# Spread stage: the Pool engine's row scatter reorganised into two parts, with a new scratch tile

A Trainium2 kernel in raw Bass, reviewed for correctness before it was run.

## The reference

~~~python
import numpy as np
import jax
import jax.numpy as jnp
def _softmax(x, axis=-1):
    return jax.nn.softmax(x, axis=axis)
def _gelu(x):
    return jax.nn.gelu(x, approximate=True)
def _silu(x):
    return jax.nn.silu(x)
def _sigmoid(x):
    return jax.nn.sigmoid(x)
def _layernorm(x, axis=-1, eps=1e-05):
    m = jnp.mean(x, axis=axis, keepdims=True)
    v = jnp.var(x, axis=axis, keepdims=True)
    return (x - m) / jnp.sqrt(v + eps)
def _scatter_add(tgt, idx, src, axis=0):
    return tgt.at[idx].add(src)
def _segment_sum(src, seg, n):
    return jax.ops.segment_sum(src, seg, n)
kernel_name = 'mk_gnn_resnorm_d2_gnn_r8_538fb1'
def setup_inputs(seed: int=0):
    np.random.seed(seed)
    _w = jnp.asarray
    def _rec_inputs():
        import jax
        import jax.numpy as jnp
        _gk = jax.random.key(seed)
        x = -0.0005121 + 1.001 * jax.random.normal(jax.random.fold_in(_gk, 1), (6250, 64), jnp.float32)
        _s = jax.random.randint(jax.random.fold_in(_gk, 2), (100000,), 0, 6250, jnp.int32)
        _d = jax.random.randint(jax.random.fold_in(_gk, 3), (100000,), 0, 6250, jnp.int32)
        _loop = jnp.arange(6250, dtype=jnp.int32)
        src = jnp.concatenate([_s, _d, _loop])
        dst = jnp.concatenate([_d, _s, _loop])
        _o = jnp.argsort(dst, stable=True)
        src = src[_o]
        dst = dst[_o]
        edge_attr_64 = -5.3897e-05 + 0.999841 * jax.random.normal(jax.random.fold_in(_gk, 11), (206250, 64), jnp.float32)
        return (x, src, dst, edge_attr_64)
    x, src, dst, edge_attr_64 = _rec_inputs()
    def _L0_gnn_setup():
        import jax, jax.numpy as jnp
        import numpy as np
        N_NODES = 6250
        N_EDGES = 50000
        DIM = 64
        HEADS = 4
        BN_EPS = 1e-05
        def glorot(key, shape, fan_in, fan_out):
            std = np.sqrt(6.0 / (fan_in + fan_out))
            return jax.random.uniform(key, shape, jnp.float32, -std, std)
        def segment_softmax(a, seg, num_segments):
            m = jax.ops.segment_max(a, seg, num_segments=num_segments)
            e = jnp.exp(a - m[seg])
            s = jax.ops.segment_sum(e, seg, num_segments=num_segments)
            return e / (s[seg] + 1e-16)
        key = jax.random.key(seed)
        ks = jax.random.split(key, 6)
        x = jax.random.normal(ks[0], (N_NODES, DIM), jnp.float32)
        edge_attr = jax.random.normal(ks[1], (N_EDGES, DIM), jnp.float32)
        edge_index = jax.random.randint(ks[2], (2, N_EDGES), 0, N_NODES, jnp.int64)
        W = glorot(ks[3], (2 * DIM, HEADS * DIM), 2 * DIM, HEADS * DIM)
        att = glorot(ks[4], (1, HEADS, 2 * DIM), 2 * DIM, 1)
        bias = jnp.zeros((DIM,), jnp.float32)
        bn_gamma = jnp.ones((HEADS,), jnp.float32)
        bn_beta = jnp.zeros((HEADS,), jnp.float32)
        return {'x': x, 'edge_attr': edge_attr, 'W': W, 'att': att, 'bias': bias, 'bn_gamma': bn_gamma, 'bn_beta': bn_beta, 'edge_index': edge_index}
    _L0_gnn_all = _L0_gnn_setup()
    _L0_gnn_in = {k: v for k, v in _L0_gnn_all.items() if k in ('W', 'att', 'bias', 'bn_gamma', 'bn_beta')}
    del _L0_gnn_all
    def _L1_gnn_setup():
        import jax, jax.numpy as jnp
        import numpy as np
        N_NODES = 12500
        def gcn_conv(x, src, dst, W, b):
            n = x.shape[0]
            h = x @ W
            ones = jnp.ones(src.shape[0], dtype=x.dtype)
            deg = jax.ops.segment_sum(ones, dst, num_segments=n)
            dinv = jnp.where(deg > 0, jax.lax.rsqrt(deg), 0.0)
            norm = dinv[src] * dinv[dst]
            msgs = h[src] * norm[:, None]
            out = jax.ops.segment_sum(msgs, dst, num_segments=n)
            return out + b
        key = jax.random.key(seed)
        ks = jax.random.split(key, 4)
        d = 64
        n_edges = 156250
        x = jax.random.normal(ks[0], (N_NODES, d), dtype=jnp.float32)
        edge_index = jax.random.randint(ks[1], (2, n_edges), 0, N_NODES, dtype=jnp.int64)
        W1 = jax.random.normal(ks[2], (d, d), dtype=jnp.float32) / np.sqrt(d)
        b1 = jnp.zeros((d,), dtype=jnp.float32)
        W2 = jax.random.normal(ks[3], (d, d), dtype=jnp.float32) / np.sqrt(d)
        b2 = jnp.zeros((d,), dtype=jnp.float32)
        return {'x': x, 'edge_index': edge_index, 'W1': W1, 'b1': b1, 'W2': W2, 'b2': b2}
    _L1_gnn_all = _L1_gnn_setup()
    _L1_gnn_in = {k: v for k, v in _L1_gnn_all.items() if k in ('W1', 'b1', 'W2', 'b2')}
    del _L1_gnn_all
    return {'x': x, 'src': src, 'dst': dst, 'edge_attr_64': edge_attr_64, 'L0_gnn_W': _L0_gnn_in['W'], 'L0_gnn_att': _L0_gnn_in['att'], 'L0_gnn_bias': _L0_gnn_in['bias'], 'L0_gnn_bn_gamma': _L0_gnn_in['bn_gamma'], 'L0_gnn_bn_beta': _L0_gnn_in['bn_beta'], 'L1_gnn_W1': _L1_gnn_in['W1'], 'L1_gnn_b1': _L1_gnn_in['b1'], 'L1_gnn_W2': _L1_gnn_in['W2'], 'L1_gnn_b2': _L1_gnn_in['b2']}
def reference(x, src, dst, edge_attr_64, L0_gnn_W, L0_gnn_att, L0_gnn_bias, L0_gnn_bn_gamma, L0_gnn_bn_beta, L1_gnn_W1, L1_gnn_b1, L1_gnn_W2, L1_gnn_b2):
    import jax
    import jax.numpy as jnp
    def _L0_gnn_ref(x, edge_attr, W, att, bias, bn_gamma, bn_beta, edge_index):
        import jax, jax.numpy as jnp
        import numpy as np
        N_NODES = 6250
        N_EDGES = 50000
        DIM = 64
        HEADS = 4
        BN_EPS = 1e-05
        def glorot(key, shape, fan_in, fan_out):
            std = np.sqrt(6.0 / (fan_in + fan_out))
            return jax.random.uniform(key, shape, jnp.float32, -std, std)
        def segment_softmax(a, seg, num_segments):
            m = jax.ops.segment_max(a, seg, num_segments=num_segments)
            e = jnp.exp(a - m[seg])
            s = jax.ops.segment_sum(e, seg, num_segments=num_segments)
            return e / (s[seg] + 1e-16)
        act = jax.nn.softplus
        i, j = (edge_index[0], edge_index[1])
        x_i = x[i]
        x_j = x[j]
        out_i = act(jnp.concatenate([x_i, edge_attr], -1) @ W).reshape(-1, HEADS, DIM)
        out_j = act(jnp.concatenate([x_j, edge_attr], -1) @ W).reshape(-1, HEADS, DIM)
        alpha = act((jnp.concatenate([out_i, out_j], -1) * att).sum(-1))
        mu = alpha.mean(0)
        var = alpha.var(0)
        alpha = (alpha - mu) * jax.lax.rsqrt(var + BN_EPS) * bn_gamma + bn_beta
        alpha = act(alpha)
        alpha = segment_softmax(alpha, i, N_NODES)
        msg = out_j * alpha[:, :, None]
        aggr = jax.ops.segment_sum(msg, i, num_segments=N_NODES)
        out = aggr.mean(1) + bias
        return out
    def _L1_gnn_ref(x, edge_index, W1, b1, W2, b2):
        import jax, jax.numpy as jnp
        import numpy as np
        N_NODES = 12500
        def gcn_conv(x, src, dst, W, b):
            n = x.shape[0]
            h = x @ W
            ones = jnp.ones(src.shape[0], dtype=x.dtype)
            deg = jax.ops.segment_sum(ones, dst, num_segments=n)
            dinv = jnp.where(deg > 0, jax.lax.rsqrt(deg), 0.0)
            norm = dinv[src] * dinv[dst]
            msgs = h[src] * norm[:, None]
            out = jax.ops.segment_sum(msgs, dst, num_segments=n)
            return out + b
        n = x.shape[0]
        loop = jnp.arange(n, dtype=edge_index.dtype)
        src = jnp.concatenate([edge_index[0], loop])
        dst = jnp.concatenate([edge_index[1], loop])
        h = gcn_conv(x, src, dst, W1, b1)
        h = gcn_conv(h, src, dst, W2, b2)
        return jax.nn.relu(h)
    edge_index = jnp.stack([src, dst])
    x = _layernorm(x + _L0_gnn_ref(x, edge_attr_64, L0_gnn_W, L0_gnn_att, L0_gnn_bias, L0_gnn_bn_gamma, L0_gnn_bn_beta, edge_index), axis=-1)
    x = _layernorm(x + _L1_gnn_ref(x, edge_index, L1_gnn_W1, L1_gnn_b1, L1_gnn_W2, L1_gnn_b2), axis=-1)
    return x
_drawn_inputs = setup_inputs
def setup_inputs(seed=0):
    import zlib
    import numpy as np
    out = dict(_drawn_inputs(seed))
    spreads = {'L0_gnn_bias': (0.0, 0.1),
     'L0_gnn_bn_gamma': (1.0, 0.6),
     'L0_gnn_bn_beta': (0.0, 0.8),
     'L1_gnn_b1': (0.0, 0.1),
     'L1_gnn_b2': (0.0, 0.1)}
    factors = {}
    for name, (base, spread) in spreads.items():
        noise = np.random.default_rng([zlib.crc32(name.encode()), seed]).standard_normal(out[name].shape)
        drawn = base * np.exp(spread * noise) if base else spread * noise
        out[name] = jnp.asarray(drawn.astype(out[name].dtype))
    for name, factor in factors.items():
        out[name] = (out[name] * factor).astype(out[name].dtype)
    return out
~~~

## The kernel before

This version passed the check below.

Parts that the change does not touch are left out, as marked.

~~~python
import concourse.bass as bass
from concourse import mybir
from contextlib import ExitStack
fp32 = mybir.dt.float32
bf16 = mybir.dt.bfloat16
i32 = mybir.dt.int32
ALU = mybir.AluOpType
ACT = mybir.ActivationFunctionType
AX = mybir.AxisListType
P = 128
D = 64
H = 4
C = H * D
K = 8
UT = 2
BU = 6
PRE = 3
BC = 7
GD = 8
GB = P // GD
GT = 3
REL = 12
WIN = 42
PARTS = 3
RW = C + D + 2
NR_BUF = 4
GQ = GB // NR_BUF
CODE = 1024
EXACT = 256
RANGE = 60.0
fp16 = mybir.dt.float16
CAP_SP = 20.0
EXP_CAP = 4.0e8
BN_EPS = 1e-5
LN_EPS = 1e-5
# ... lines 36 to 64 left out
def span(a, w):
    return slice(a, a + w) if isinstance(a, int) else bass.ds(a, w)
def wait(eng, semaphore, value):
    if not isinstance(value, int) or value > 0:
# ... lines 69 to 102 left out
def gnn_kernel(nc, x, src, dst, ea, W, att, bias, gamma, beta, W1, b1, W2, b2, out):
    z = Sizes(x.shape[0], src.shape[0])
    NB, HB = z.NB, z.HB
# ... lines 106 to 111 left out
    def sb(ctx, name, shape, dt):
        return ctx.enter_context(nc.sbuf_tensor(own(name), shape, dt))
    def ps(ctx, name, shape, dt):
        return ctx.enter_context(nc.psum_tensor(own(name), shape, dt))
    def sem(ctx, name):
# ... lines 117 to 119 left out
        stages[ctx].append(nc.alloc_semaphore(own(name)))
# ... lines 121 to 124 left out
    with top:
        m = {"x_in": x}
        m["rows"] = [nc.dram_tensor(f"rows{h}", (P * n, RW), fp32).ap() for h, n in enumerate(z.TTR)]
        m["rows_d"] = nc.dram_tensor("rows_d", (P * z.TTD, 2), fp32).ap()
        m["ptab"] = nc.dram_tensor("ptab", (HB * P * PARTS, C), bf16).ap()
        m["dlow"] = nc.dram_tensor("dlow", (P, z.NG * K), bf16).ap()
        m["blk"] = nc.dram_tensor("blk", (3, P * z.UC), i32).ap()
        m["pairs"] = nc.dram_tensor("pairs", (z.NG * P * K + GT * P, 2), fp32).ap()
        m["adj"] = nc.dram_tensor("adj", (NB, P, NB * P), bf16).ap()
        m["gtab"] = [nc.dram_tensor(f"gtab{n}", (NB * P, D), fp32).ap() for n in range(2)]
# ... lines 135 to 199 left out
def key_stage(nc, z, m, sb, ps, sem, x, src, dst):
    NB, HB, NG, T = z.NB, z.HB, z.NG, z.NG * K
    with ExitStack() as ctx:
# ... lines 203 to 282 left out
        def _(eng):
            eng.wait_ge(cleared, 4)
            load_keys(eng, key[:, 0, :], src, 0)
            load_keys(eng, key[:, 1, :], dst, 0)
            rows = dst[0:rows_flat * T].rearrange("(p t) -> p t", t=T)
            tail = dst[rows_flat * T:z.E].rearrange("(o t) -> o t", o=1)
            eng.dma_start(flat[0:rows_flat, 0:T], rows).then_inc(loaded, 16)
            eng.dma_start(flat[rows_flat:rows_flat + 1, 0:tail_flat], tail).then_inc(loaded, 16)
            with nc.allow_non_contiguous_dma(reason="one number of each row"):
                eng.dma_start(flat[0:rows_flat - 1, T:T + 1], rows[1:rows_flat, 0:1]).then_inc(loaded, 16)
                eng.dma_start(flat[rows_flat - 1:rows_flat, T:T + 1], tail[:, 0:1]).then_inc(loaded, 16)
            whole = z.N // P
# ... lines 295 to 341 left out
        def _(eng):
# ... lines 343 to 445 left out
            for h, (a, b) in enumerate(((0, cut), (cut, T))):
                for n in range(HB):
# ... lines 448 to 450 left out
                    eng.wait_ge(v, c.n)
            eng.sem_inc(tallied, 1)
            eng.wait_ge(counted, 1)
            eng.tensor_copy(cnt[:, :, :].rearrange("p n h -> p (n h)"), psc[:, 0:2 * HB]).then_inc(v, c.up() and 1)
# ... lines 455 to 488 left out
        def _(eng):
# ... lines 490 to 497 left out
            eng.wait_ge(step_used[(REL - 1) % 2], REL // 2)
            eng.sem_inc(starts_summed, 1)
            eng.wait_ge(ends_ready, 2)
            for n in range(2):
# ... lines 502 to 506 left out
def tally_stage(nc, z, m, sb, ps, sem):
    HB, NG = z.HB, z.NG
    with ExitStack() as ctx:
# ... lines 510 to 537 left out
            c = Count()
            def done(ins):
                ins.then_inc(v, c.up() and 1)
                eng.wait_ge(v, c.n)
            def one_hots(i):
                for j in range(2):
                    wait(eng, oh_used[j], i)
                    eng.tensor_tensor(oh[j][:, :].rearrange("p (k h) -> p k h", h=HB),
                                      m["io50"][:, None, :].to_broadcast([P, K, HB]),
                                      m["hi_dst"][:, span((2 * i + j) * K, K)][:, :, None].to_broadcast([P, K, HB]),
                                      ALU.is_equal).then_inc(oh_ready[j], 1)
            rounds(eng, NG // 2, one_hots)
            eng.wait_ge(counted, 1)
            done(eng.tensor_reduce(cnt[:, :], psc[:, 0:K * HB].rearrange("p (k h) -> p h k", h=HB), AX.X, ALU.add))
            done(eng.tensor_scalar(cnti[:, :], cnt[:, :], float(P * UT - 1), None, ALU.add))
            done(eng.tensor_scalar(cnti[:, :], cnti[:, :], 8, None, ALU.arith_shift_right))
            done(eng.tensor_copy(uni[:, :], cnti[:, :]))
            done(eng.tensor_tensor_scan(incl[:, :], m["onesf"][:, 0:HB], uni[:, :], 0.0, ALU.mult, ALU.add))
            done(eng.tensor_tensor(cnt[:, :], incl[:, :], uni[:, :], ALU.subtract))
            done(eng.tensor_scalar(m["base"][:, 2, :], cnt[:, :], float(P * UT), None, ALU.mult))
            eng.wait_ge(made, 1)
            done(eng.tensor_tensor(cmp[:, :, :], uidx[:, :, None].to_broadcast([P, z.UC, HB]),
                                   incl[:, None, :].to_broadcast([P, z.UC, HB]), ALU.is_ge))
            done(eng.tensor_reduce(blkf[:, :], cmp[:, :, :], AX.X, ALU.add))
            eng.tensor_scalar(blki[:, :], blkf[:, :], float(z.NB), None, ALU.min).then_inc(blk_ready, 1)
        @block.tensor
        def _(eng):
            def counts(i, first=False, last=False):
                for j in range(2):
                    eng.wait_ge(oh_ready[j], i + 1)
                    eng.matmul(psc[:, 0:K * HB], m["onesb"][:, :], oh[j][:, :], start=(first and j == 0),
                               stop=(last and j == 1), skip_group_check=True).then_inc(oh_used[j], 1)
            counts(0, first=True)
            with eng.Fori(1, NG // 2 - 1) as i:
                counts(i)
            counts(NG // 2 - 1, last=True)
            eng.wait_ge(oh_used[1], NG // 2)
            eng.sem_inc(counted, 1)
def spread_stage(nc, z, m, sb, ps, sem, ea):
    NB, HB, NG = z.NB, z.HB, z.NG
    PW = PARTS * WIN
    LO, DST = C + D, C + D + 1
    with ExitStack() as ctx:
        rows = [sb(ctx, f"rowS{s}", [P, K, RW], fp32) for s in range(NR_BUF)]
        idx = [sb(ctx, f"idx{s}", [P, K], i32) for s in range(NR_BUF)]
        oh = [sb(ctx, f"ohr{j}", [P, K + 1, HB], bf16) for j in range(2)]
        ranks = sb(ctx, "ranks", [P, K, HB], fp32)
        posf = sb(ctx, "posf", [P, K], fp32)
        posi = sb(ctx, "posi", [P, K], i32)
        lane = sb(ctx, "lane", [P, K], i32)
        tile = sb(ctx, "tile", [P, K], i32)
        eaS = [sb(ctx, f"eaS{j}", [P, K, D], fp32) for j in range(2)]
        eaT = [sb(ctx, f"eaT{j}", [P, K // 2, P], fp32) for j in range(2)]
        low = [sb(ctx, f"low{j}", [P, K * P], bf16) for j in range(2)]
        ohT = [sb(ctx, f"ohT{j}", [P, P, K], bf16) for j in range(2)]
        win = [sb(ctx, f"win{j}", [P, C], bf16) for j in range(2)]
        lg = [sb(ctx, f"lgS{h}", [P, 2, 2 * C], fp32) for h in range(2)]
        pair = [sb(ctx, f"pairS{q}", [P, GT, 2], fp32) for q in range(GQ)]
        code = [sb(ctx, f"code{r}", [P, GT], fp32) for r in range(2)]
        one_s = [sb(ctx, f"one_s{r}", [P, GT, P], bf16) for r in range(2)]
        one_c = [sb(ctx, f"one_c{r}", [P, GT, z.GC], bf16) for r in range(2)]
        cnts = [sb(ctx, f"cnts{u}", [P, NB, GB, GD], bf16) for u in range(2)]
        turned = ps(ctx, "turnedS", [P, K // 2, P], fp32)
        pre = [ps(ctx, f"preS{h}", [P, 2, 2 * C], fp32) for h in range(2)]
        psr = ps(ctx, "psr", [P, 512], fp32)
        psa = [ps(ctx, f"psa{r}", [P, 512], fp32) for r in range(2)]
        cleared, v, begun = sem(ctx, "ohpad"), sem(ctx, "v_spread"), sem(ctx, "scatter_begun")
        ea_in = [sem(ctx, f"ea_in{j}") for j in range(2)]
        ea_kept = sem(ctx, "ea_kept")
        sent = [sem(ctx, f"sent{s}") for s in range(NR_BUF)]
        low_in = [sem(ctx, f"low_in{j}") for j in range(2)]
        win_in = [sem(ctx, f"win_in{j}") for j in range(2)]
        pair_in, cols_made, built, copied = ([sem(ctx, f"{n}{q}") for q in range(GQ)] for n in (
            "pair_in", "cols_made", "built", "copied"))
        oh_ready, ohT_made, ranked, summed, idx_ready, turned_ready, evacuated = (sem(ctx, n) for n in (
            "oh_ready", "ohT_made", "ranked", "summed", "idx_ready", "turned_ready", "evacuated"))
        pre_ready, exp_done, out_ready = ([sem(ctx, f"{n}S{h}") for h in range(2)] for n in (
            "pre_ready", "exp_done", "out_ready"))
        code_ready = sem(ctx, "code_ready")
        deg_ready = sem(ctx, "deg_ready")
        stored = [sem(ctx, f"adj_stored{u}") for u in range(2)]
        block = ctx.enter_context(nc.Block())
        full, tail = z.rem // K, z.rem % K
        ea_g = ea[0:(NG - 1) * P * K, :].rearrange("(g p k) d -> g p k d", p=P, k=K)
        last = ea[(NG - 1) * P * K:z.E, :]
        low_g = m["dlow"].rearrange("p t -> (p t)").rearrange("(g o e) -> g o e", o=1, e=P * K)
        def step(b, s):
            return NR_BUF * b + s
        def later(b, s, d):
            return b + (s + d) // NR_BUF, (s + d) % NR_BUF
        def ea_landed(b, s):
# ... lines 629 to 647 left out
        def _(eng):
            def load_ea(b, s):
# ... lines 650 to 660 left out
                else:
                    a = ea_g[t] if isinstance(t, int) else ea_g[bass.ds(t, 1)].rearrange("o p k d -> (o p) k d")
                    eng.dma_start(to, a).then_inc(ea_in[j], 16)
            def load_low(b, s):
                j = s % 2
                t = step(b, s)
                wait(eng, ohT_made, t - 1)
                a = low_g[t] if isinstance(t, int) else low_g[bass.ds(t, 1)].rearrange("a o e -> (a o) e")
                eng.dma_start(low[j][0:PW, :], a.to_broadcast([PW, P * K])).then_inc(low_in[j], 16)
            def load_window(b, s):
                j = s % 2
                t = step(b, s)
                d = eng.value_load(m["dst"][0:1, span(t * K, 1)], min_val=0, max_val=z.N - 1)
                wait(eng, pre_ready[1], t - 1)
                eng.dma_start(win[j][0:PW, :], m["ptab"][bass.ds(d * PARTS, PW), :]).then_inc(win_in[j], 16)
            def load_pairs(b, s, q):
                t = step(b, s)
                e = eng.value_load(m["startS"][0:1, span(t * GQ + q, 1)], min_val=0, max_val=NG * P * K)
                wait(eng, cols_made[q], t)
                eng.dma_start(pair[q][:, :, :].rearrange("p k c -> p (k c)"),
                              m["pairs"][bass.ds(e, GT * P), :].rearrange("(p k) c -> p (k c)", k=GT))\
                   .then_inc(pair_in[q], 16)
            def body(b, s):
                near, two = later(b, s, 1), later(b, s, 2)
                if exists(*two):
                    load_ea(*two)
                    load_low(*two)
                more = dense(near[0])
                if more:
                    load_pairs(*near, 0)
                    load_pairs(*near, 1)
                if exists(*two):
                    load_window(*two)
                if more:
                    load_pairs(*near, 2)
                    load_pairs(*near, 3)
            def blocks(b):
                for s in range(NR_BUF):
                    body(b, s)
            for s in range(2):
                load_ea(0, s)
                load_low(0, s)
                load_window(0, s)
            for q in range(GQ):
                load_pairs(0, 0, q)
            rounds(eng, NB, blocks)
            after(eng, body)
        @block.gpsimd
        def _(eng):
            def scatter(b, s, h=1):
                t = step(b, s)
                eng.wait_ge(ea_kept, t + 1)
                eng.wait_ge(idx_ready, t + 1)
                for o in out_ready:
                    eng.wait_ge(o, t + 1)
                eng.sem_inc(begun, 1)
                for k in range(K):
                    eng.indirect_dma_start(
                        out=m["rows"][h], out_offset=bass.IndirectOffsetOnAxis(ap=idx[s][:, k:k + 1], axis=0),
                        in_=rows[s][:, k, :], in_offset=None).then_inc(sent[s], 16)
            def blocks(b, h):
                for s in range(NR_BUF):
                    scatter(b, s, h)
            by_half(eng, blocks)
            after(eng, scatter)
            for s in range(NR_BUF):
                eng.wait_ge(sent[s], (NG + NR_BUF - 1 - s) // NR_BUF * 16 * K)
        @block.vector
        def _(eng):
            steps = 6
            def hots(b, s):
                j = s % 2
                t = step(b, s)
                wait(eng, ranked, t - 1)
                eng.tensor_tensor(
                    oh[j][:, 0:K, :], m["io50"][:, None, :].to_broadcast([P, K, HB]),
                    m["hi_src"][:, span(t * K, K)][:, :, None].to_broadcast([P, K, HB]),
                    ALU.is_equal).then_inc(oh_ready, 1)
            def windows(b, s):
                j = s % 2
                t = step(b, s)
                eng.wait_ge(low_in[j], (turns(b, s) + 1) * 16)
                wait(eng, pre_ready[1], t - 1)
                eng.tensor_scalar(ohT[j][0:PW, :, :].rearrange("p l k -> p (l k)"), low[j][0:PW, :],
                                  m["wsc"][0:PW, span(t, 1)], None, ALU.is_equal).then_inc(ohT_made, 1)
            def rank(b, s, h, between):
                t = step(b, s)
                j = s % 2
                count = Count()
                def own(ins, k):
                    ins.then_inc(v, count.up() and 1)
                    between(k)
                    eng.wait_ge(v, t * steps + count.n)
                wait(eng, sent[s], b * 16 * K)
                eng.tensor_copy(rows[s][:, :, LO], m["nlo"][:, span(t * K, K)])
                eng.tensor_copy(rows[s][:, :, DST].bitcast(i32), m["dst"][:, span(t * K, K)])
                eng.wait_ge(ranked, t + 1)
                own(eng.tensor_tensor(
                    ranks[:, :, :], psr[:, 0:K * HB].rearrange("p (k h) -> p k h", h=HB),
                    m["base"][:, h, None, :].to_broadcast([P, K, HB]), ALU.add), 0)
                if closes(b, s):
                    eng.wait_ge(deg_ready, b)
                    eng.tensor_copy(m["deg"][:, span(b - 1, 1)], psr[:, (K + 1) * HB:(K + 1) * HB + 1])
                eng.tensor_tensor(m["base"][:, h, :], m["base"][:, h, :],
                                  psr[:, K * HB:(K + 1) * HB], ALU.add).then_inc(summed, 1)
# ... lines 766 to 770 left out
                assert count.n == steps
                eng.scalar_tensor_tensor(idx[s][:, :], lane[:, :], float(z.TTR[h]), tile[:, :], ALU.mult, ALU.add)\
                   .then_inc(idx_ready, 1)
            def codes(b, s, q):
# ... lines 775 to 827 left out
        def _(eng):
# ... lines 829 to 840 left out
            def softplus(b, s, h):
                t = step(b, s)
                eng.wait_ge(pre_ready[h], t + 1)
                wait(eng, out_ready[h], t)
                eng.activation(lg[h][:, :, :], pre[h][:, :, :], ACT.Exp,
                               accum_out=m["exps"][:, span(2 * t + h, 1)]).then_inc(exp_done[h], 1)
                eng.wait_ge(exp_done[h], t + 1)
                eng.activation(rows[s][:, 4 * h:4 * h + 4, 0:C].rearrange("p (a q) c -> p q a c", q=2),
                               lg[h][:, :, :].rearrange("p q (a c) -> p q a c", c=C), ACT.Ln,
                               bias=1.0).then_inc(out_ready[h], 1)
            def evacuate(b, s):
                t = step(b, s)
                eng.wait_ge(turned_ready, t + 1)
                wait(eng, pre_ready[1], t - 1)
                eng.activation(eaT[s % 2][:, :, :], turned[:, :, :], ACT.Copy).then_inc(evacuated, 1)
                wait(eng, sent[s], b * 16 * K)
                eng.wait_ge(ea_in[s % 2], ea_landed(b, s))
                eng.activation(rows[s][:, :, C:C + D], eaS[s % 2][:, :, :], ACT.Copy).then_inc(ea_kept, 1)
            def body(b, s, u=None):
                nxt = later(b, s, 1)
# ... lines 861 to 868 left out
                if u is not None:
                    keep(b, s, 2, u)
                    keep(b, s, 3, u)
                    if s == NR_BUF - 1:
                        for q in range(GQ):
                            eng.wait_ge(copied[q], step(b, s) + 1)
                        to = m["adj"][b] if isinstance(b, int) else m["adj"][bass.ds(b, 1)].rearrange("o p c -> (o p) c")
                        eng.dma_start(to, cnts[u][:, :, :, :].rearrange("p s g d -> p (s g d)")).then_inc(stored[u], 16)
            def one(b, u):
# ... lines 878 to 974 left out
def sort_stage(nc, z, m, sb, ps, sem):
    HB, NG, T = z.HB, z.NG, z.NG * K
    n_sort = NG // 2
    with ExitStack() as ctx:
        rows = [sb(ctx, f"rowD{j}", [P, K, 2], fp32) for j in range(2)]
        oh = [sb(ctx, f"ohd{j}", [P, K + 1, HB], bf16) for j in range(2)]
        ohlo = [sb(ctx, f"ohlo{j}", [P, K, P], bf16) for j in range(2)]
# ... lines 982 to 986 left out
        tile = sb(ctx, "tileD", [P, K], i32)
        idx = [sb(ctx, f"idxD{j}", [P, K], i32) for j in range(2)]
        filld = sb(ctx, "filld", [P, z.TTD, 2], fp32)
        psr = [ps(ctx, f"psrD{j}", [P, 512], fp32) for j in range(2)]
        psd = ps(ctx, "psd", [P, 512], fp32)
        cleared, lob_ready, deg_ready = sem(ctx, "ohpadD"), sem(ctx, "lob_ready"), sem(ctx, "deg_readyD")
        filled, fill_ready = sem(ctx, "filled_d"), sem(ctx, "filld_ready")
        sent = [sem(ctx, f"sentD{j}") for j in range(2)]
        oh_ready = [sem(ctx, f"ohd_ready{j}") for j in range(2)]
        oh_used = [sem(ctx, f"ohd_used{j}") for j in range(2)]
# ... lines 997 to 999 left out
        v = sem(ctx, "v_sortD")
        begun = sem(ctx, "scatterD_begun")
        block = ctx.enter_context(nc.Block())
        @block.sync
# ... lines 1004 to 1007 left out
        def _(eng):
# ... lines 1009 to 1011 left out
            def scatter(i):
                for j in range(2):
                    eng.wait_ge(idx_ready[j], i + 1)
                    eng.sem_inc(begun, 1)
                    for k in range(K):
                        eng.indirect_dma_start(
                            out=m["rows_d"], out_offset=bass.IndirectOffsetOnAxis(ap=idx[j][:, k:k + 1], axis=0),
                            in_=rows[j][:, k, :], in_offset=None).then_inc(sent[j], 16)
            rounds(eng, n_sort, scatter)
            for j in range(2):
                eng.wait_ge(sent[j], n_sort * 16 * K)
        @block.vector
        def _(eng):
# ... lines 1025 to 1036 left out
            def rank(i, j):
                g = (2 * i + j) * K
                step = Count()
                def own(ins):
                    ins.then_inc(v, step.up() and 1)
                    eng.wait_ge(v, (i * 2 + j) * steps + step.n)
                wait(eng, sent[j], i * 16 * K)
                eng.tensor_copy(rows[j][:, :, 0].bitcast(i32), m["src"][:, span(g, K)])
                eng.tensor_copy(rows[j][:, :, 1], m["lo"][:, span(g, K)])
                eng.wait_ge(ranked[j], i + 1)
                own(eng.tensor_tensor(
# ... lines 1048 to 1056 left out
                assert step.n == steps
                eng.scalar_tensor_tensor(idx[j][:, :], lane[:, :], float(z.TTD), tile[:, :], ALU.mult, ALU.add)\
                   .then_inc(idx_ready[j], 1)
            for j in range(2):
# ... lines 1061 to 1093 left out
def chunk_transform(nc, z, ctx, sb, ps, sem, m, name, source, w_sb, w_dma, cols, finish, each=None, set_up=None):
# ... lines 1095 to 1099 left out
    per = 512 // cols
    copied, turned, turned_sb, times, finished, w_in, begun = (
        sem(ctx, f"{name}_{s}") for s in ("copied", "turned", "evac", "times", "finished", "w_in", "begun"))
    block = ctx.enter_context(nc.Block())
    first = 4
# ... lines 1105 to 1108 left out
    else:
        @block.gpsimd
        def _(eng):
            eng.sem_inc(joined, 1)
    def over(eng, emit):
        if each:
# ... lines 1115 to 1138 left out
    def _(eng):
        def chunk(i):
            eng.wait_ge(copied, i + 1)
            wait(eng, turned_sb, i)
            eng.sem_inc(begun, 1)
            for b in range(BC):
                q = 0 if b < first else 1
# ... lines 1146 to 1162 left out
def table_stage(nc, z, m, sb, ps, sem, W):
    HB = z.HB
    with ExitStack() as ctx:
        Wsb = sb(ctx, "Wsb", [P, C], fp32)
        part = sb(ctx, "part", [P, BC * C], fp32)
        bits = [sb(ctx, f"bits{j}", [P, BC, PARTS, C], bf16) for j in range(2)]
        blank = sb(ctx, "blank", [P, PARTS * C], bf16)
# ... lines 1170 to 1175 left out
        table = m["ptab"].rearrange("(b p n) c -> p b (n c)", p=P, n=PARTS)
        rows = [r.rearrange("(p t) c -> p t c", p=P) for r in m["rows"]]
        def finish(eng, i, psW, finished):
            j = i % 2
# ... lines 1180 to 1190 left out
            for q, w in enumerate(widths):
                eng.tensor_tensor(flat(part[:, q * per:q * per + w], w), flat(psW[q][:, 0:w], w), cols(0, q, w),
                                  ALU.subtract).then_inc(v, 1)
            eng.wait_ge(v, i * 4 * nq + 2 * nq)
            for q, w in enumerate(widths):
                eng.tensor_copy(cols(1, q, w), flat(part[:, q * per:q * per + w], w)).then_inc(v, 1)
            eng.wait_ge(v, i * 4 * nq + 3 * nq)
            for q, w in enumerate(widths):
                eng.tensor_tensor(flat(part[:, q * per:q * per + w], w), flat(part[:, q * per:q * per + w], w),
                                  cols(1, q, w), ALU.subtract).then_inc(v, 1)
            eng.wait_ge(v, i * 4 * nq + 4 * nq)
            for q, w in enumerate(widths):
                ins = eng.tensor_copy(cols(2, q, w), flat(part[:, q * per:q * per + w], w))
            ins.then_inc(finished, 1)
        def each(eng, i):
# ... lines 1206 to 1215 left out
        def set_up(block):
            fills = [(h, t) for h in range(2) for t in range(z.groups[h] * K, z.TTH[h], 5 * UT)]
            @block.gpsimd
            def _(eng):
# ... lines 1220 to 1225 left out
                for h, t in fills:
                    n = min(5 * UT, z.TTH[h] - t)
                    eng.dma_start(rows[h][:, t:t + n, :], fill[:, 0:n, :]).then_inc(filled, 16)
                eng.wait_ge(filled, 16 * (1 + len(fills)))
                for h in range(2):
                    for b in range(HB):
                        u = eng.value_load(m["lastu"][0:1, h, b:b + 1], min_val=0, max_val=z.NUH[h] + HB - 1)
                        eng.dma_start(rows[h][:, bass.ds(u * UT, UT), :], fill[:, 0:UT, :]).then_inc(filled, 16)
                eng.wait_ge(filled, 16 * (1 + len(fills) + 2 * HB))
        chunk_transform(nc, z, ctx, sb, ps, sem, m, "tab", m["xn"], Wsb[0:D, :], w_dma, C, finish, each, set_up)
def half_stage(nc, z, m, sb, ps, sem, att):
    HB, NU = z.HB, z.NU
    n_it = NU // BU
    with ExitStack() as ctx:
# ... lines 1240 to 1263 left out
        block = ctx.enter_context(nc.Block())
        rows = [r.rearrange("(p t) c -> p t c", p=P) for r in m["rows"]]
        def tiles(i, j, h):
            h = int(i >= z.its[0]) if isinstance(i, int) else h
            return rows[h][:, span(((i - h * z.its[0]) * BU + j) * UT, UT)]
        def last(i):
            return isinstance(i, int) and i == n_it - 1
# ... lines 1271 to 1283 left out
        def _(eng):
            def body(i, h):
                for j in range(BU):
                    o, c = before(i, j, 2, BU)
                    eng.wait_ge(row_in[j], (i + 1) * 16)
                    wait(eng, x_turned[o], c)
                    eng.sem_inc(keeping, 1)
                    eng.tensor_copy(eaC[j % 2][:, :, :], buf[j][:, :, 0, C:C + D]).then_inc(ea_kept[j], 1)
            paired_parts(eng, z.its, body)
# ... lines 1293 to 1363 left out
        def _(eng):
# ... lines 1365 to 1374 left out
            def product(i, j, b):
# ... lines 1376 to 1383 left out
                for k in range(UT):
                    for n in range(PARTS):
                        mm = eng.matmul(pre[j % PRE][:, k, 0:C], oneT[q][:, k * P:(k + 1) * P],
                                        P3[:, bass.ds(b, 1), n, :].rearrange("p o c -> p (o c)"), start=False,
                                        stop=(n == PARTS - 1), skip_group_check=True)
                mm.then_inc(pre_ready[j], 1)
# ... lines 1390 to 1398 left out
def edge_stage(nc, z, m, sb, ps, sem, att, W):
    HB, NU = z.HB, z.NU
    n_it = NU // BU
    with ExitStack() as ctx:
# ... lines 1403 to 1426 left out
        parts_in = sem(ctx, "partsg_in")
        begun = sem(ctx, "gather_begun")
        storing = sem(ctx, "store_begun")
        kept = sem(ctx, "sums_kept")
        block = ctx.enter_context(nc.Block())
        rows = [r.rearrange("(p t) c -> p t c", p=P) for r in m["rows"]]
        def tiles(i, j, h):
            h = int(i >= z.its[0]) if isinstance(i, int) else h
            return rows[h][:, span(((i - h * z.its[0]) * BU + j) * UT, UT)]
        def last(i):
            return isinstance(i, int) and i == n_it - 1
        @block.sync
        def _(eng):
# ... lines 1440 to 1449 left out
            def store(i, j, h):
                q = j % 2
                eng.wait_ge(sp_ready[j], i + 1)
                eng.sem_inc(storing, 1)
                eng.dma_start(tiles(i, j, h)[:, :, 0:C],
                              sp[q][:, :, 1, :, :].rearrange("p k h d -> p k (h d)")).then_inc(stored[j], 16)
# ... lines 1456 to 1466 left out
        def _(eng):
            def gather(i, h):
                for j in range(BU):
                    eng.wait_ge(row_in[j], (i + 1) * 16)
                    eng.sem_inc(begun, 1)
                    for k in range(UT):
                        eng.indirect_dma_start(
                            out=buf[j][:, k, 0:D], out_offset=None, in_=m["x_in"],
                            in_offset=bass.IndirectOffsetOnAxis(
                                ap=buf[j][:, k, 2 * D + 1:2 * D + 2].bitcast(i32), axis=0)).then_inc(got[j], 16)
            paired_parts(eng, z.its, gather)
        @block.vector
# ... lines 1479 to 1563 left out
        def _(eng):
# ... lines 1565 to 1576 left out
            def product(i, j, b):
# ... lines 1578 to 1581 left out
                for k in range(UT):
# ... lines 1583 to 1586 left out
                    for n in range(3):
                        mm = eng.matmul(pre[j % PRE][:, k, 0, :], oneT[q][:, k * P:(k + 1) * P],
                                        P3[:, bass.ds(b, 1), n, :].rearrange("p o c -> p (o c)"), start=False,
                                        stop=(n == 2), skip_group_check=True)
                mm.then_inc(pre_ready[j], 1)
# ... lines 1592 to 1609 left out
def softmax_stage(nc, z, m, sb, ps, sem, gamma, beta):
    TT = z.TT
    A = m["alpha"]
# ... lines 1613 to 1714 left out
def node_max_stage(nc, z, m, sb, ps, sem):
    A = m["alpha"]
    with ExitStack() as ctx:
# ... lines 1718 to 1746 left out
        def _(eng):
            def block_of(i, k):
                return eng.value_load(m["blkS"][0:1, 0, span(i, 1)], min_val=0, max_val=z.HB - 1)
            def maxima(i):
                b = block_of(i, 0)
                for k in range(UT):
# ... lines 1753 to 1759 left out
                    eng.wait_ge(taken, t + 1)
                    a = mx[:, bass.ds(b, 1), :].rearrange("p o h -> p (o h)")
                    eng.tensor_tensor(a, a, tmax[:, :], ALU.max).then_inc(maxed, 1)
                    eng.wait_ge(maxed, t + 1)
# ... lines 1764 to 1779 left out
        def _(eng):
# ... lines 1781 to 1787 left out
            def look_up(i):
                b = eng.value_load(m["blkS"][0:1, 0, span(i, 1)], min_val=0, max_val=z.HB - 1)
                for k in range(UT):
# ... lines 1791 to 1793 left out
                    eng.wait_ge(hot_kept, t + 1)
                    eng.matmul(psm[:, 0:H], hotT[:, :], mx[:, bass.ds(b, 1), :].rearrange("p o h -> p (o h)"),
                               start=True, stop=True).then_inc(looked_up, 1)
            rounds(eng, z.NU, turn)
            rounds(eng, z.NU, look_up)
def weight_stage(nc, z, m, sb, ps, sem):
    A = m["alpha"]
# ... lines 1801 to 1817 left out
def message_stage(nc, z, m, sb, ps, sem):
    n_it = z.NU // BU
    with ExitStack() as ctx:
        oj = [sb(ctx, f"oj{j}", [P, UT, H, D], fp32) for j in range(BU)]
        ND = BU
# ... lines 1823 to 1831 left out
        block = ctx.enter_context(nc.Block())
        rows = [r.rearrange("(p t) c -> p t c", p=P) for r in m["rows"]]
        def tiles(i, j, h):
            h = int(i >= z.its[0]) if isinstance(i, int) else h
            return rows[h][:, span(((i - h * z.its[0]) * BU + j) * UT, UT)]
        def last(i):
            return isinstance(i, int) and i == n_it - 1
# ... lines 1839 to 1867 left out
        def _(eng):
# ... lines 1869 to 1877 left out
            def add(i, j, b):
                eng.wait_ge(summed[j], i + 1)
                o, c = before(i, j, 1, BU)
                wait(eng, added[o], c)
                a = m["acc"][:, bass.ds(b, 1), :].rearrange("p o c -> p (o c)")
                eng.tensor_tensor(a, a, psm[j][:, 0:C + H], ALU.add).then_inc(added[j], 1)
            def body(i, h):
# ... lines 1885 to 1934 left out
def node_stage(nc, z, m, sb, ps, sem, bias):
    NB = z.NB
# ... lines 1937 to 2013 left out
def dense_stage(nc, z, m, sb, ps, sem, n):
    NB, NS = z.NB, BC
    with ExitStack() as ctx:
        parts = sb(ctx, f"parts{n}", [P, NB, 3, D], bf16)
        rest = m["agg"][:, 0:NB, :]
        adj = [sb(ctx, f"adj{n}{j}", [P, NB, P], bf16) for j in range(NS)]
        psz = [ps(ctx, f"psz{n}{j}", [P, 512], fp32) for j in range(NS)]
# ... lines 2021 to 2024 left out
        def _(eng):
            def load(i):
                for j in range(NS):
                    wait(eng, summed[j], i)
                    b = i * NS + j
                    a = m["adj"][b] if isinstance(b, int) else m["adj"][bass.ds(b, 1)].rearrange("o p c -> (o p) c")
                    eng.dma_start(adj[j][:, :, :].rearrange("p s d -> p (s d)"), a).then_inc(adj_in[j], 16)
            rounds(eng, NB // NS, load)
        @block.vector
        def _(eng):
# ... lines 2035 to 2038 left out
            done(eng.tensor_copy(parts[:, :, 0, :], m["gs"][:, :, :]))
            done(eng.tensor_tensor(rest, m["gs"][:, :, :], parts[:, :, 0, :], ALU.subtract))
            done(eng.tensor_copy(parts[:, :, 1, :], rest))
            done(eng.tensor_tensor(rest, rest, parts[:, :, 1, :], ALU.subtract))
            done(eng.tensor_copy(parts[:, :, 2, :], rest))
            def keep(i):
                for j in range(NS):
# ... lines 2046 to 2063 left out
def gather_stage(nc, z, m, sb, ps, sem, n):
    n_it = z.NUD // BU
    with ExitStack() as ctx:
        wrote = sem(ctx, f"wrote{n}")
        rd = sb(ctx, f"rd{n}", [P, z.TTD, 2], fp32)
        idx = [sb(ctx, f"gidx{n}{q}", [P, BU * UT], i32) for q in range(2)]
        g = [sb(ctx, f"gx{n}{q}", [P, UT, D], fp32) for q in range(2 * BU)]
        one = [sb(ctx, f"oneg{n}{q}", [P, UT, P], fp32) for q in range(2)]
        psg = [ps(ctx, f"psg{n}{q}", [P, 512], fp32) for q in range(BU)]
        NS = 2 * BU
        rd_in, cleared, begun = sem(ctx, f"rd_in{n}"), sem(ctx, f"agg_zero{n}"), sem(ctx, f"begun{n}")
        idx_ready = [sem(ctx, f"gidx_ready{n}{q}") for q in range(2)]
        got, one_ready, summed, added = ([sem(ctx, f"{s}{n}_{j}") for j in range(NS)] for s in (
# ... lines 2077 to 2091 left out
        def _(eng):
            eng.wait_ge(rd_in, 16)
            def emit(i, a):
                for j in range(BU):
                    wait(eng, got[a * BU + j], i * 16 * UT)
                t = (2 * i + a) * BU * UT
                eng.copy(idx[a][:, :], rd[:, span(t, BU * UT), 0].bitcast(i32)).then_inc(idx_ready[a], 1)
            bodies(eng, emit)
        @block.gpsimd
        def _(eng):
            eng.memset(m["agg"][:, :, :], 0.0).then_inc(cleared, 1)
            eng.wait_ge(wrote, 16)
            def emit(i, a):
                eng.wait_ge(idx_ready[a], i + 1)
                for j in range(BU):
                    s = a * BU + j
                    wait(eng, summed[s], i)
                    eng.sem_inc(begun, 1)
                    for k in range(UT):
                        eng.indirect_dma_start(
                            out=g[s][:, k, :], out_offset=None, in_=m["gtab"][n],
                            in_offset=bass.IndirectOffsetOnAxis(ap=idx[a][:, j * UT + k:j * UT + k + 1], axis=0))\
                           .then_inc(got[s], 16)
            bodies(eng, emit)
        @block.vector
        def _(eng):
# ... lines 2118 to 2128 left out
            def add(i, a, j):
# ... lines 2130 to 2134 left out
                wait(eng, added[o], c)
                t = m["agg"][:, bass.ds(b, 1), :].rearrange("p o c -> p (o c)")
                eng.tensor_tensor(t, t, psg[j][:, 0:D], ALU.add).then_inc(added[s], 1)
            def emit(i, a):
# ... lines 2139 to 2156 left out
def close_stage(nc, z, m, sb, ps, sem, n, b, out):
    NB = z.NB
    with ExitStack() as ctx:
# ... lines 2160 to 2182 left out
        def _(eng):
# ... lines 2184 to 2191 left out
            if n:
                done(eng.scalar_tensor_tensor(x, hn, 0.0, x, ALU.max, ALU.add))
                norm.vector(eng, x, hn, v, c)
                eng.sem_inc(normed, 1)
_INS = ['x', 'src', 'dst', 'edge_attr_64', 'L0_gnn_W', 'L0_gnn_att', 'L0_gnn_bias', 'L0_gnn_bn_gamma',
        'L0_gnn_bn_beta', 'L1_gnn_W1', 'L1_gnn_b1', 'L1_gnn_W2', 'L1_gnn_b2']
def kernel(**inputs):
# ... lines 2199 to 2204 left out
    for name in _INS:
        a = _np.ascontiguousarray(inputs[name])
        arrays[f"in_{name}_dram"] = a
        args.append(nc.dram_tensor(f"in_{name}_dram", a.shape, _mybir.dt.from_np(a.dtype), kind="ExternalInput").ap())
    shape = inputs['x'].shape
    args.append(nc.dram_tensor("out_0_dram", shape, _mybir.dt.float32, kind="ExternalOutput").ap())
# ... lines 2211 to 2214 left out
~~~

## The change

Each step scatters eight rows per partition from `rows[s]` to DRAM. ScalarE produces them in two halves of four, so the first half can be sent as soon as `out_ready[0]` rises instead of waiting for both halves. A Pool memset of a scratch tile after each half spaces the bursts of indirect DMAs, so that they share the DMA engines more evenly with the loads on the sync queue.

~~~diff
--- before.py
+++ after.py
@@ -579,8 +579,9 @@
     LO, DST = C + D, C + D + 1
     with ExitStack() as ctx:
         rows = [sb(ctx, f"rowS{s}", [P, K, RW], fp32) for s in range(NR_BUF)]
         idx = [sb(ctx, f"idx{s}", [P, K], i32) for s in range(NR_BUF)]
+        rest = sb(ctx, "rest", [P, 1408], fp32)
         oh = [sb(ctx, f"ohr{j}", [P, K + 1, HB], bf16) for j in range(2)]
         ranks = sb(ctx, "ranks", [P, K, HB], fp32)
         posf = sb(ctx, "posf", [P, K], fp32)
         posi = sb(ctx, "posi", [P, K], i32)
@@ -710,15 +711,16 @@
             def scatter(b, s, h=1):
                 t = step(b, s)
                 eng.wait_ge(ea_kept, t + 1)
                 eng.wait_ge(idx_ready, t + 1)
-                for o in out_ready:
-                    eng.wait_ge(o, t + 1)
-                eng.sem_inc(begun, 1)
-                for k in range(K):
-                    eng.indirect_dma_start(
-                        out=m["rows"][h], out_offset=bass.IndirectOffsetOnAxis(ap=idx[s][:, k:k + 1], axis=0),
-                        in_=rows[s][:, k, :], in_offset=None).then_inc(sent[s], 16)
+                for part in range(2):
+                    eng.wait_ge(out_ready[part], t + 1)
+                    eng.sem_inc(begun, 1)
+                    for k in range(part * K // 2, (part + 1) * K // 2):
+                        eng.indirect_dma_start(
+                            out=m["rows"][h], out_offset=bass.IndirectOffsetOnAxis(ap=idx[s][:, k:k + 1], axis=0),
+                            in_=rows[s][:, k, :], in_offset=None).then_inc(sent[s], 16)
+                    eng.memset(rest[:, :], 0.0)
             def blocks(b, h):
                 for s in range(NR_BUF):
                     scatter(b, s, h)
             by_half(eng, blocks)
~~~

## The check

The check is the build for the chip, then a run in the instruction-level simulator with its race detector on. The run must end, and the outputs must be finite and agree with the reference within bounds. The ways it can end:

A. it passes
B. a data race: two accesses to the same memory (SBUF, PSUM or DRAM) that nothing orders, a PSUM bank conflict among them
C. a semaphore race: a wait that different increments can meet, or an increment or clear that is not ordered with a wait and can change what the wait sees
D. deadlock or hang: instructions wait on each other for ever, whether the build finds the cycle, the simulator stops, or the run times out
E. NaN or inf turns up in an output or on the way
F. wrong values: finite, but they differ from the reference by more than the check allows
G. a read of memory that was never written or still holds another tile's data, or an access out of bounds
H. the build refuses the kernel: no space, an operand or instruction that the hardware rules do not allow, or a check of the builder such as low-precision accumulation
I. the chip stops the program with an error

## The review, before the run

**Which rows each half may send.** `softplus(b, s, h)` writes `rows[s][:, 4 * h:4 * h + 4, 0:C]` and then increments `out_ready[h]`. The new loop sends `range(part * K // 2, (part + 1) * K // 2)`. With K = 8 that is k = 0..3 after `out_ready[0]` and k = 4..7 after `out_ready[1]`. The rearrangement `"p (a q) c -> p q a c"` only permutes rows inside a block of four. While the first half is being read, ScalarE may be writing rows 4..7. These start at element 4·322, where row 3 ends, so the ranges are disjoint.

**The other columns of a row.** `C:C+D` comes from `evacuate`, ordered by `ea_kept >= t + 1`. `LO` and `DST` are VectorE copies issued before the `idx[s]` instruction that increments `idx_ready`. Both waits still stand ahead of either half. Safe.

**Reuse of `rows[s]` and `idx[s]`.** A trip still makes eight DMAs of 16, so `sent[s]` rises by 128. `rank` and `evacuate` wait for `b * 16 * K`, the complete count of all earlier trips. Both waits precede the trip's own `idx_ready` and `ea_kept`, so an early first half cannot feed its increments into them. The closing wait `(NG + NR_BUF - 1 - s) // NR_BUF * 16 * K` keeps its total. Safe.

**`begun`.** It now rises twice per step, about 404 times for some 202 groups. No wait on it appears in the shown code. It only gives the preceding waits an instruction to land on.

**Deadlock.** Pool waits for `out_ready[0]`, then `out_ready[1]`, in the order of the halves. ScalarE's waits on Pool's work go through `sent`, for scatters four steps back. The second half of step t never has to finish before ScalarE can produce it. No cycle.

**Scatter destinations.** Index computation and target rows are unchanged. The eight DMAs of a step were already unordered among themselves, so splitting them adds no DRAM conflict.

**SBUF space.** `rest` takes 1408·4 = 5632 bytes per partition. With NB = 49, HB = 50 and an assumed GC of 392, the stage holds four row tiles (41,216), `cnts` (25,088), `lg` (8,192), `eaS`/`eaT`/`low`/`ohT` (16,384) and smaller tiles, about 107.5 KB with `rest`. The long-lived tables are partly hidden. The key arrays look like 35 to 40 KB, plus node data. The Trainium skill's SBUF page gives about 208 KiB usable, so this probably fits, though hidden allocations leave some doubt.

**`rest` itself, the least trusted place.** `eng.memset(rest[:, :], 0.0)` has no `then_inc`, and the next half writes the same bytes again. Nothing reads them, so no stale or uninitialised value can reach an output. The only conflict inside the stage is write after write on Pool.

The Trainium skill's GPSIMD page warns about a Pool instruction that reads partitions a different Q7 core wrote. Here each core rewrites its own 16 partitions, in its own order, with the same value. A strict detector could still object. The kernel takes care within one engine elsewhere: `wait(eng, out_ready[h], t)` on ScalarE guards its own earlier read of `lg[h]`. That line covers a write after a read, and does not show that repeated writes need a semaphore.

**End of stage.** The last memset is followed by the `sent` waits and the exit of the `nc.Block()`, after which the space may be reused. This relies on the block exit waiting for Pool to go idle. The `sent` waits themselves say nothing about a memset. The block's code is not shown, so this is the second open point.

**Numerics, shapes, names.** No value changes. `part` is local to `scatter`; the other `rest` is local to `dense_stage`, and tile names go through `own`.

Chances: A 64, B 19, C 2, D 3, E 1, F 2, G 1, H 7, I 1.

Forecast: A.

## The result

The version failed with a data race.

~~~text
RaceCondition: Single-core race (core 0)
WRITE(rest) without proper synchronization with prior op WRITE(rest) which is Pool instruction #148, but this WRITE is only synchronized with Pool instructions through #143.
Prior Instruction I-3876 :  PL Memset out=[dt.float32@rest_set:[[1408, 128], [1, 1408]]] mode=Const constant=0 
Current Instruction I-3891 :  PL Memset out=[dt.float32@rest_set:[[1408, 128], [1, 1408]]] mode=Const constant=0 
~~~

## The repair

A later version passed the same check. Against the failing version:

~~~diff
--- before.py
+++ after.py
@@ -574,19 +574,18 @@
             eng.wait_ge(oh_used[1], NG // 2)
             eng.sem_inc(counted, 1)
 def spread_stage(nc, z, m, sb, ps, sem, ea):
     NB, HB, NG = z.NB, z.HB, z.NG
     PW = PARTS * WIN
     LO, DST = C + D, C + D + 1
     with ExitStack() as ctx:
         rows = [sb(ctx, f"rowS{s}", [P, K, RW], fp32) for s in range(NR_BUF)]
         idx = [sb(ctx, f"idx{s}", [P, K], i32) for s in range(NR_BUF)]
-        rest = sb(ctx, "rest", [P, 1408], fp32)
         oh = [sb(ctx, f"ohr{j}", [P, K + 1, HB], bf16) for j in range(2)]
         ranks = sb(ctx, "ranks", [P, K, HB], fp32)
         posf = sb(ctx, "posf", [P, K], fp32)
         posi = sb(ctx, "posi", [P, K], i32)
         lane = sb(ctx, "lane", [P, K], i32)
         tile = sb(ctx, "tile", [P, K], i32)
         eaS = [sb(ctx, f"eaS{j}", [P, K, D], fp32) for j in range(2)]
         eaT = [sb(ctx, f"eaT{j}", [P, K // 2, P], fp32) for j in range(2)]
         low = [sb(ctx, f"low{j}", [P, K * P], bf16) for j in range(2)]
@@ -713,19 +712,20 @@
                 eng.wait_ge(ea_kept, t + 1)
                 eng.wait_ge(idx_ready, t + 1)
                 for part in range(2):
                     eng.wait_ge(out_ready[part], t + 1)
                     eng.sem_inc(begun, 1)
                     for k in range(part * K // 2, (part + 1) * K // 2):
                         eng.indirect_dma_start(
                             out=m["rows"][h], out_offset=bass.IndirectOffsetOnAxis(ap=idx[s][:, k:k + 1], axis=0),
                             in_=rows[s][:, k, :], in_offset=None).then_inc(sent[s], 16)
-                    eng.memset(rest[:, :], 0.0)
+                    if part == 0:
+                        eng.wait_ge(sent[s], b * 16 * K + 16 * K // 2)
             def blocks(b, h):
                 for s in range(NR_BUF):
                     scatter(b, s, h)
             by_half(eng, blocks)
             after(eng, scatter)
             for s in range(NR_BUF):
                 eng.wait_ge(sent[s], (NG + NR_BUF - 1 - s) // NR_BUF * 16 * K)
         @block.vector
         def _(eng):
~~~

## Which parts matter

Each of these was run through the same check:

- only the part of the repair at lines 722 to 722 (from `eng.memset(rest[:, :], 0.0)`) of the failing version: passed the check

## Why

**The fault.** The change adds one line at the end of each half of a scatter: `eng.memset(rest[:, :], 0.0)`. There is a single tile, `rest = sb(ctx, "rest", [P, 1408], fp32)`, and every trip writes all of it twice, once for each value of `part`. The memset has no `then_inc`, so it raises no semaphore when it finishes.

**How the message comes about.** Follow Pool from one memset to the next. After the memset of part 0 it executes `eng.wait_ge(out_ready[part], t + 1)`, then `eng.sem_inc(begun, 1)`, four indirect DMAs and the second memset. The wait is met by ScalarE's `Ln` activation, which depends on `exp_done` and, through it, on `pre_ready`. Nothing on that path is released by the memset.

From the memset of part 1 to the next step's first memset, Pool also waits on `ea_kept` and `idx_ready`. Those come from ScalarE and VectorE, which may have waited on `sent[s]`. But those waits count the DMAs of earlier trips of the slot, which were issued before the memset, so their arrival says nothing about it.

So neither gap between two memsets holds a wait that covers the earlier one. The tool reports this: the second `WRITE(rest)` is "only synchronized with Pool instructions through #143", while the prior write is "Pool instruction #148". Both print the same pattern, `[[1408, 128], [1, 1408]]`, so they cover the same bytes. Program order on Pool does not count as order for the detector here.

**What the repair does.** The replacement at line 722 takes the memset away and puts `if part == 0: eng.wait_ge(sent[s], b * 16 * K + 16 * K // 2)` in its place. That part alone passed the check, so it is sufficient. With the memset gone, neither access named in the message exists. This cures the fault and does not merely hide it.

The new wait is consistent. Earlier trips of slot `s` give 128 each, which is `b * 16 * K`. The four DMAs of the first half give 64, which is `16 * K // 2`. At that moment nothing more has been issued on `sent[s]`, so the wait passes only when the whole first half has landed. It still separates the two halves, as the memset had been placed to do.

**What has nothing to do with it.** Removing the declaration of `rest` is not needed: the passing part left the tile in place, unused. The split of the eight DMAs into two halves, the separate waits on `out_ready[part]` and the second `sem_inc` of `begun` all remain in the repaired version, and it passed.

**What is not settled.** Deleting the memset without adding the wait was not run. By the reading above it would remove this race as well, since the orderings of `rows[s]` and `idx[s]` do not rest on the new wait. Keeping the memset with its own `then_inc` and a Pool wait on that count before the next memset was not run either. The message does not show which trip or which of the two gaps it names, nor through which semaphore Pool is known to be past #143.

## On a chip

Probably only the checker objects. The Trainium skill's GPSIMD page says that each Q7 core handles its own 16 partitions of every instruction and starts the next after finishing its share, so each core overwrites its own zeros with zeros, and no shown code reads this tile. No chip run is shown, and whether a last memset could outlive the stage and hit reused space depends on block code that is not printed.

## The review in hindsight

The review found the exact place. It named `rest` as the least trusted, stated that the memset "has no `then_inc`, and the next half writes the same bytes again", and gave B a chance of 19. It still forecast A.

The step that went wrong is the argument that each core "rewrites its own 16 partitions, in its own order, with the same value". That speaks to harm on the chip, while the check asks whether anything orders two accesses. The review allowed that "A strict detector could still object", yet its forecast leaned on the detector crediting Pool's program order or the equal values.

It then set aside the `lg[h]` guard because it "does not show that repeated writes need a semaphore". A closer example was printed. In `tally_stage`, `cnt` is written by a `tensor_reduce` and later rewritten by `done(eng.tensor_tensor(cnt[:, :], incl[:, :], uni[:, :], ALU.subtract))`. Both go through `done`, which adds `ins.then_inc(v, c.up() and 1)` and `eng.wait_ge(v, c.n)`, so the same engine waits for its own earlier write, though the reads in between need those waits too.

Against that habit, a repeated full-tile write that no wait covers stood out. Asking which wait could cover the first memset has the answer "none" before any run.

The findings on the half ranges, the `sent` counts and the absence of a cycle agree with the repaired version, which keeps the split and passed.

## What to carry to other kernels

When a change adds a filler or delay instruction, treat its output like any other buffer: for a tile rewritten every trip, look for what orders one write after the next, even on one engine, with the same value and with no reader. An instruction without `then_inc` reports nothing itself; look for a later compute instruction of its engine, not a DMA, whose completion raises a semaphore, as the `idx_ready` instruction does for the `LO` and `DST` copies, and for a wait on that count; between two accesses on one engine an explicit drain serves too, as does a barrier that drains the engine. Waits on DMAs issued before it do not stand in for it. Harmlessness on the chip does not predict that the race detector will accept the code. If the aim is to space out DMAs, a wait on their own semaphore touches no memory, and here it passed.
